# A change to a kernel

A Trainium2 kernel in raw Bass. Each change is traced through the code before it is run; then its result is given, and at the end why.

## The inputs

From the reference program:

~~~python
kernel_name = 'mk_lm_tower_d1_tok_ids768_r4_644d17'
~~~

The reference program's inputs, by name, type and shape:

~~~text
x: int32 [32, 256]
L0_tok_embedding: float32 [8000, 192]
L0_tok_pos_enc: float32 [256, 192]
L0_tok_ln_g: float32 [4, 192]
L0_tok_ln_b: float32 [4, 192]
L0_tok_Win: float32 [4, 384, 192]
L0_tok_b_in: float32 [4, 384]
L0_tok_convw: float32 [4, 192, 4]
L0_tok_convb: float32 [4, 192]
L0_tok_Wd: float32 [4, 192, 192]
L0_tok_bd: float32 [4, 192]
L0_tok_WB: float32 [4, 192, 192]
L0_tok_bB: float32 [4, 192]
L0_tok_WC: float32 [4, 192, 192]
L0_tok_bC: float32 [4, 192]
L0_tok_Wout: float32 [4, 192, 192]
L0_tok_bout: float32 [4, 192]
L0_attn_wq: float32 [192, 192]
L0_attn_bq: float32 [192]
L0_attn_wk: float32 [192, 192]
L0_attn_bk: float32 [192]
L0_attn_wv: float32 [192, 192]
L0_attn_bv: float32 [192]
L0_attn_wo: float32 [192, 192]
L0_attn_bo: float32 [192]
L0_ffn_weight_t: int8 [192, 192]
L0_ffn_bias: float32 [192]
~~~

## The kernel

This version passes the check below. Parts that the changes do not touch are left out, as marked.

~~~python
from contextlib import ExitStack
import numpy as np
import concourse.bass as bass
from concourse import mybir
F32 = mybir.dt.float32
I32 = mybir.dt.int32
U32 = mybir.dt.uint32
BF16 = mybir.dt.bfloat16
ALU = mybir.AluOpType
ACT = mybir.ActivationFunctionType
AX = mybir.AxisListType.X
P = 128
D = 192
HI, LO = 128, 64
S = 256
CT = 4
# ... lines 17 to 21 left out
EPS = 1e-5
# ... lines 23 to 30 left out
def wait(eng, sem, value):
    if isinstance(value, int) and value <= 0:
        return
    eng.wait_ge(sem, value)
def build(nc, tokens, embedding, pos_enc, w_uv_d, w_z_d, w_o_d, gain_d, vec_d, bout, w_qkv_d, b_qkv_d, w_out_d,
          b_out_d, w_ffn_d, b_ffn_d, rope_d, out):
    L = w_uv_d.shape[1]
    V = embedding.shape[0]
    NT = tokens.shape[0]
    NCH = NT // CT
    ITEMS = L * NCH
    FIRST = 4
    with ExitStack() as ctx:
        def sb(name, shape, dt=F32):
            return ctx.enter_context(nc.sbuf_tensor(name, shape, dt))
        def ps(name):
            return ctx.enter_context(nc.psum_tensor(name, [P, 2, 512], F32))
        def sem(name):
            return ctx.enter_context(nc.semaphore(name))
        vec = sb("vec", [P, L, 2, NV])
        gain = sb("gain", [P, L, 3, 2])
        bo_row = sb("bo_row", [P, L, D])
        pos = sb("pos", [P, 2, D])
        ident = sb("ident", [P, P])
        ones = sb("ones", [P, 1])
        const = sb("const", [P, 3, CT])
# ... lines 57 to 60 left out
        w_out = sb("w_out", [P, 2, D])
        b_out = sb("b_out", [P, D])
        w_ffn_words = sb("w_ffn_words", [P, 2, D // 4], I32)
        w_ffn = sb("w_ffn", [P, 2, D], BF16)
        b_ffn = sb("b_ffn", [P, D])
# ... lines 66 to 71 stand in the diff
        idx = sb("idx", [P, NT], I32)
        rows_memory = ctx.enter_context(ExitStack())
        raw_qkv = rows_memory.enter_context(nc.sbuf_tensor("raw_qkv", [P, 4, CT * D], F32))[:, 0:3, 0:3 * D]
        layers_memory = ctx.enter_context(ExitStack())
        def sa(name, shape, dt=F32):
# ... lines 77 to 79 left out
        gain_rows = sa("gain_rows", [P, 2, P])
# ... lines 81 to 84 left out
        xs = sa("xs", [P, CT, 2 * D], F32R)
# ... lines 86 to 91 left out
        w_o = sa("w_o", [P, L, 2, D])
        stats = sa("stats", [P, CT, 6])
        mv = sa("mv", [P, CT, 2])
        lnt = sa("lnt", [P, 3, CT])
        rstd = sa("rstd", [P, 2, CT])
# ... lines 97 to 111 left out
        ysb = sa("ysb", [P, 2, CT])
# ... lines 113 to 148 left out
        s_zero = sem("s_zero")
# ... lines 150 to 152 left out
        s_idx = sem("s_idx")
        base_by_act = sem("base_by_act")
        base_by_dve = sem("base_by_dve")
        s_base = [sem(f"s_base{k}") for k in range(2)]
        s_first = [sem(f"s_first{k}") for k in range(FIRST)]
# ... lines 158 to 163 stand in the diff
        sums_ready = sem("sums_ready")
        means_done = sem("means_done")
        w_centred = sem("w_centred")
        w_biased = sem("w_biased")
        w_rounded = sem("w_rounded")
        w_split = sem("w_split")
        mean_spread = sem("mean_spread")
# ... lines 171 to 190 left out
        uc_ready = sem("uc_ready")
# ... lines 192 to 221 left out
        def items_of(t, n):
            return t[:, n * CT * D:(n + 1) * CT * D].rearrange("p (b d) -> p b d", b=2)
        positions = pos[:].rearrange("p h d -> p (h d)")[:, None, :].broadcast_to([P, 2, 2 * D])
        def tile_of(c, k):
            return bass.ds((c * CT + k) * D, D)
        def steps(eng, step, fetches=False):
            LEAD = 6
            for l in range(L):
                for k in range(NCH if fetches and l == 0 else LEAD):
                    m = l * NCH + k
                    step(lambda lag, m=m: item(m - lag), l, k)
# ... lines 233 to 235 left out
                with eng.Fori(0, (last - LEAD) // 2) as j:
                    for s in range(2):
                        base = LEAD + s
                        step(lambda lag, l=l, base=base, j=j: (
                            l * NCH + base - lag + 2 * j, l, base - lag + 2 * j, (base - lag) % 2), l, None)
                for m in range(l * NCH + last, (l + 1) * NCH):
                    step(lambda lag, m=m: item(m - lag), l, m - l * NCH)
            for m in range(ITEMS, ITEMS + 3):
                step(lambda lag, m=m: item(m - lag), L, m - ITEMS)
        def item(n):
            return (n, n // NCH, n % NCH, n % 2) if 0 <= n < ITEMS else None
        def first_of_layer(it):
# ... lines 248 to 253 stand in the diff
        QKV_COLS = ((0, 2 * D), (2 * D, 3 * D))
        def prepared(l, k, place):
            return l + 1 if k == place + (PREP_LATER if l == 0 else 0) and l + 1 < L else None
        SEQ = NT // 2
        LEAD2 = 10
# ... lines 259 to 280 left out
        def _(sp):
            sp.dma_start(tok_i[:], tokens).then_inc(s_tok, 16)
            sp.dma_start(pos[:], pos_enc.rearrange("(h p) d -> p h d", p=P)).then_inc(s_pos, 16)
            sp.dma_start(gain[:], gain_d).then_inc(s_w, 16)
            sp.dma_start(vec[:], vec_d).then_inc(s_w, 16)
            def layer_loads(l):
                wait(sp, w_split, 4 * l)
# ... lines 288 to 305 stand in the diff
            sp.dma_start(b_qkv[:], b_qkv_d.broadcast_to([P, 3 * D])).then_inc(s_w2, 16)
            sp.dma_start(b_out[:], b_out_d.broadcast_to([P, D])).then_inc(s_w2, 16)
            sp.dma_start(b_ffn[:], b_ffn_d.broadcast_to([P, D])).then_inc(s_w2, 16)
            sp.dma_start(rope[:], rope_d).then_inc(s_w2, 16)
            layer_loads(1)
            for n in range(10, NCH):
                base(n)
            sp.dma_start(raw_qkv, w_qkv_d).then_inc(s_w2, 16)
            for l in range(2, L):
                layer_loads(l)
            def step(at):
                it = at(3)
                if it is not None:
                    n, s = it
                    wait(sp, mt_saved, n + 1)
                    for j in range(2):
                        sp.dma_start(q_t[HS * j + AUG:HS * j + AUG + 1, s, :, :].bitcast(F32),
                                     mx_t[j * H // 2:(j + 1) * H // 2, s, :].bitcast(F32)).then_inc(mt_placed[s], 16)
                it = at(7)
                if it is not None:
                    n, s = it
                    wait(sp, y_ready, n + 1)
                    sp.dma_start(out.rearrange("b (k p) d -> b p k d", p=P)[n], y_out[:, s]).then_inc(s_out[s], 16)
            steps2(sp, step)
            for s in range(2):
                sp.wait_ge(s_out[s], 16 * SEQ // 2)
# ... lines 332 to 334 left out
        def _(pool):
            nc.gpsimd.memset(ident[:], 0.0).then_inc(s_ident, 1)
            pool.wait_ge(s_ident, 1)
            nc.gpsimd.affine_select(out=ident[:], in_=ident[:], compare_op=ALU.not_equal, fill=1.0, base=0,
                                    pattern=[[-1, P]], channel_multiplier=1).then_inc(s_ident, 1)
            nc.gpsimd.memset(ones[:], 1.0).then_inc(s_ones, 1)
            def fetch(n):
                s = n % 2
                if n < 2:
                    pool.wait_ge(base_by_act, n + 1)
                elif n < FIRST:
                    pool.wait_ge(base_by_dve, n - 1)
                else:
                    pool.wait_ge(s_base[s], 8 * (n - s - FIRST) + 16)
                    wait(pool, s_rows[s], 8 * CT * (n - s - FIRST))
                for k in range(CT):
                    row = n * CT + k
                    nc.gpsimd.indirect_dma_start(
# ... lines 353 to 365 stand in the diff
                for k in range(2):
                    nc.gpsimd.tensor_tensor(w_uv_rest[:, s, k, :], raw_uv[:, k, :], w_uv[:, s, k, :].bitcast(F32),
                                            ALU.subtract).then_inc(w_split, 1)
                for k in range(2):
                    nc.gpsimd.tensor_tensor(w_z_rest[:, s, k, :], raw_z[:, k, :], w_z[:, s, k, :].bitcast(F32),
                                            ALU.subtract).then_inc(w_split, 1)
            def weight_sums(l):
                pool.wait_ge(means_done, l)
                pool.wait_ge(s_layer[l], W_LAYER)
                for j in range(2):
                    nc.gpsimd.tensor_tensor(sums[:, j, :], raw_uv[:, 0, :],
                                            gain[:, l, 0, j:j + 1].broadcast_to([P, UV_COLS]), ALU.mult
                                            ).then_inc(sums_step, 1)
                    nc.gpsimd.tensor_tensor(sums_low[:, j, :], raw_uv[0:LO, 1, :],
                                            gain[0:LO, l, 1, j:j + 1].broadcast_to([LO, UV_COLS]), ALU.mult
# ... lines 381 to 386 left out
            def inverse_deviation(it):
                if it is None:
                    return
                n, l, c, s = it
                ve, y, a = lnt[:, 0, :], lnt[:, 1, :], lnt[:, 2, :]
                wait(pool, var_ready, n + 1)
                wait(pool, xs_ready, n - 1)
                nc.gpsimd.tensor_tensor(ve, mv[:, :, 1], const[:, 0, :], ALU.add).then_inc(ln_step, 1)
                wait(pool, ln_step, LN * n + 1)
                nc.gpsimd.tensor_tensor(y, ve, const[:, 1, :], ALU.pow).then_inc(ln_step, 1)
                wait(pool, ln_step, LN * n + 2)
                nc.gpsimd.tensor_tensor(a, y, y, ALU.mult).then_inc(ln_step, 1)
                wait(pool, ln_step, LN * n + 3)
                nc.gpsimd.tensor_tensor(a, a, ve, ALU.mult).then_inc(ln_step, 1)
                wait(pool, ln_step, LN * n + 4)
                nc.gpsimd.tensor_tensor(a, a, const[:, 1, :], ALU.mult).then_inc(ln_step, 1)
                wait(pool, ln_step, LN * n + 5)
                nc.gpsimd.tensor_tensor(a, a, const[:, 2, :], ALU.add).then_inc(ln_step, 1)
                wait(pool, ln_step, LN * n + 6)
                nc.gpsimd.tensor_tensor(rstd[:, s, :], y, a, ALU.mult).then_inc(rstd_ready, 1)
            def bias_rows(it):
# ... lines 408 to 417 stand in the diff
            def attention_constants():
                pool.wait_ge(uh_done, ITEMS)
                nc.gpsimd.memset(parts[:, :, :, :, :, AUG:HS].bitcast(F32), 0.0).then_inc(s_const, 1)
                nc.gpsimd.memset(v_aug[:, :, :, :, DH:2 * DH], 0.0).then_inc(s_const, 1)
                pool.wait_ge(s_const, 2)
# ... lines 423 to 425 left out
            def add_rows(n, bias, sem_):
                r = x[:, bass.ds(n * 2 * D, 2 * D)].rearrange("p (k d) -> p k d", d=D)
                nc.gpsimd.tensor_tensor(r, r, bias[:][:, None, :].broadcast_to([P, 2, D]), ALU.add).then_inc(sem_, 1)
            def inverse_deviation2(m):
                if isinstance(m, int) and m >= SEQ + 6:
# ... lines 431 to 433 left out
                wait(pool, xn1_ready, min(m, SEQ) if isinstance(m, int) else m)
                wait(pool, xn2_ready, m - 6)
                nc.gpsimd.tensor_tensor(ve, mv2[:, :, 1], const[:, 0, :], ALU.add).then_inc(ln2_step, 1)
                wait(pool, ln2_step, LN * m + 1)
                nc.gpsimd.tensor_tensor(y, ve, const[:, 1, :], ALU.pow).then_inc(ln2_step, 1)
# ... lines 439 to 443 left out
                nc.gpsimd.tensor_tensor(a, a, const[:, 1, :], ALU.mult).then_inc(ln2_step, 1)
                wait(pool, ln2_step, LN * m + 5)
                nc.gpsimd.tensor_tensor(a, a, const[:, 2, :], ALU.add).then_inc(ln2_step, 1)
# ... lines 447 to 452 left out
            def round_rows2(it):
# ... lines 454 to 456 left out
                nc.gpsimd.tensor_tensor(xs1[:, s, :, 0:D], x[:, bass.ds(n * 2 * D, 2 * D)].rearrange("p (k d) -> p k d", d=D),
                                        rstd2[:, 0:2][:, :, None].broadcast_to([P, 2, D]), ALU.mult
                                        ).then_inc(xs1_rounded, 1)
            def rotate(it, t):
# ... lines 461 to 464 left out
                for i in range(2):
                    nc.gpsimd.tensor_tensor(rot[:, 0, :, i, :], w[:, :, 1 - i, :],
                                            rope[:, 1, t, i, :][:, None, :].broadcast_to([P, 2 * H, R]), ALU.mult)
                nc.gpsimd.tensor_tensor(rot[:, 1], w,
                                        rope[:, 0, t][:, None, :, :].broadcast_to([P, 2 * H, 2, R]),
                                        ALU.mult).then_inc(roped, 1)
                wait(pool, roped, 4 * n + 2 * t + 1)
                nc.gpsimd.tensor_tensor(w, rot[:, 0], rot[:, 1], ALU.add).then_inc(roped, 1)
            def low_parts(s, t):
                for o, at_ in ((0, DH), (1, 2 * DH)):
                    last = nc.gpsimd.tensor_tensor(
                        parts[:, s, t, o, :, at_:at_ + DH],
# ... lines 477 to 484 stand in the diff
                bias_rows(at(0))
                if (to := prepared(l, k, PREP_SUMS)) is not None:
                    weight_sums(to)
                if (to := prepared(l, k, PREP_SPLIT)) is not None:
                    split_weights(to)
                if l == L and k == 0:
# ... lines 491 to 494 left out
                elif l == L and k == 1:
# ... lines 496 to 501 left out
                elif l == L and k == 2:
# ... lines 503 to 510 left out
            def step2(at):
# ... lines 512 to 517 left out
                if it is not None:
# ... lines 519 to 521 left out
                    nc.gpsimd.tensor_tensor(
                        v_aug[:, s, :, :, 0:DH], v_rows[:, s].rearrange("p k (h d) -> p k h d", d=DH),
                        b_qkv[:, 2 * D:3 * D].rearrange("p (h d) -> p h d", d=DH)[:, None].broadcast_to([P, 2, H, DH]),
# ... lines 525 to 547 left out
        def _(pe):
            pe.wait_ge(s_ident, 2)
            pe.wait_ge(s_tokstep, 4)
            nc.tensor.transpose(B_ZH[:, 0:NT], tok_n[:], ident[0:NT, 0:NT]).then_inc(s_tokT, 1)
            pe.wait_ge(s_ones, 1)
            pe.wait_ge(s_identr, 1)
            def means(l):
                pe.wait_ge(s_layer[l], W_LAYER)
                pe.wait_ge(gain_spread, 2)
                nc.tensor.matmul(B_VH[:, 0:UV_COLS], gain_rows[:, 0, :], raw_uv[:, 0, :], start=True, stop=False)
                nc.tensor.matmul(B_VH[:, 0:UV_COLS], gain_rows[0:LO, 1, :], raw_uv[0:LO, 1, :], start=False, stop=True)
# ... lines 559 to 564 left out
            def means_of_sums(l):
                pe.wait_ge(mean_spread, 1)
                pe.wait_ge(sums_ready, 2 * l)
                nc.tensor.matmul(B_ZCL[:, 0:UV_COLS], gain_rows[:, 0, :], sums[:, 0, :], start=True, stop=True)
# ... lines 569 to 572 left out
            def uv_product(l, col, out):
# ... lines 574 to 576 left out
                for k, (w, r) in enumerate(passes):
                    last = nc.tensor.matmul(out[:], w, r[:], start=(k == 0), stop=(k == len(passes) - 1))
                return last
            def z_product(l, col, b, out):
# ... lines 581 to 583 left out
                for k, (w, r) in enumerate(passes):
                    last = nc.tensor.matmul(out[:], w, r[:, b, :], start=(k == 0), stop=(k == len(passes) - 1))
                return last
            def b_low_product(l, s, out):
                for b in range(2):
# ... lines 589 to 591 left out
                    for k, (w, r) in enumerate(passes):
                        last = nc.tensor.matmul(out[:, 0:S], w, r[:, s, q], start=(b == 0 and k == 0),
                                                stop=(b == 1 and k == len(passes) - 1))
                return last
            def uv(it):
                if it is None:
# ... lines 598 to 604 stand in the diff
                wait(pe, sv_ready, n)
                uv_product(l, UV_V, B_VH).then_inc(uv_done, 1)
                wait(pe, x_updated, n - 2)
                uv_product(l, UV_H, B_UH).then_inc(uh_done, 1)
            def z_c(it, centred):
# ... lines 610 to 615 stand in the diff
                wait(pe, decay_ready, n)
                if centred is not None:
                    pe.wait_ge(w_centred, 3 * (centred + 1))
                    pe.wait_ge(w_biased, 2 * centred + 1)
                z_product(l, Z_LC, s, B_ZCL).then_inc(z_done, 1)
            def transposes(it):
# ... lines 622 to 626 left out
                for g in range(3):
                    if g == 2:
                        wait(pe, hc_step, 2 * (n - 2) - 1)
                    for k in range(CT):
                        last = nc.tensor.transpose(B_T[g][:, k * P:(k + 1) * P].bitcast(F32R),
                                                   xs[:, k, g * P:(g + 1) * P], identr[:])
                last.then_inc(t_done, 1)
            def rows(it):
                if it is None:
# ... lines 636 to 642 stand in the diff
                def out(k, y):
                    return B_O[k // 2][:, 2 * D + k % 2:2 * D + k % 2 + 1] if y else (
                        B_O[k // 2][:, (k % 2) * D:(k % 2 + 1) * D])
                def high(k):
                    return slice(k * P, (k + 1) * P)
                def low(k):
                    return slice((k % 2) * P, (k % 2 + 1) * P)
                for k in range(CT):
                    if k == 2:
                        wait(pe, dh_ready, ahead(n, 2))
                    nc.tensor.matmul(out(k, False), sv_h[:, s, high(k)], w_o[:, l, 0, :], start=(k % 2 == 0), stop=False,
                                     skip_group_check=True)
                wait(pe, hc_step, 2 * (n + 1))
                for k in range(CT):
                    nc.tensor.matmul(out(k, True), hc_h[:, high(k)], ones[:, 0:1], start=False, stop=False,
                                     skip_group_check=True)
                for k in (0, 2, 1, 3):
                    nc.tensor.matmul(out(k, False), sv_l[half(k // 2), s, low(k)], w_o[half(k // 2), l, 1, :],
# ... lines 661 to 673 left out
            def qkv_mean(part):
                lo, hi = QKV_COLS[part]
                pe.wait_ge(s_w2, W2_ALL)
                pe.wait_ge(mean_spread, 1)
                nc.tensor.matmul(B_ZCL[:, 0:hi - lo], gain_rows[:, 0, :], raw_qkv[:, 0, lo:hi], start=True, stop=False)
                nc.tensor.matmul(B_ZCL[:, 0:hi - lo], gain_rows[0:LO, 1, :], raw_qkv[0:LO, 1, lo:hi], start=False,
# ... lines 680 to 746 left out
            def turn_max(it):
# ... lines 748 to 751 left out
                for t in range(2):
                    last = nc.tensor.transpose(B_MT[0:H, t * P:(t + 1) * P], mx[:, s, t, :], ident[:])
                last.then_inc(mt_done, 1)
            X1_PARTS = [(t_, g_) for t_ in range(2) for g_ in range(3)]
            def turn_x1(it, second):
# ... lines 757 to 760 left out
                for k, (t_, g_) in enumerate(X1_PARTS[4:] if second else X1_PARTS[:4]):
# ... lines 762 to 764 left out
            def qkv_product(t_, cols, dst):
                passes = ((0, w_qkv[:, 0, cols]), (1, w_qkv[:, 1, cols]), (2, w_qkv[:, 2, cols]),
                          (0, w_qkv_rest[:, 0, cols]), (1, w_qkv_rest[:, 1, cols]))
                for k, (g_, w) in enumerate(passes):
# ... lines 769 to 783 left out
            def turn_back(it, t):
# ... lines 785 to 788 left out
                for g in range(3):
                    last = nc.tensor.transpose(B_OR[t][:, g * P:(g + 1) * P], o_t[:, g * S + t * P:g * S + (t + 1) * P],
                                               ident[:])
                last.then_inc(or_done, 1)
            def turn_o(it):
# ... lines 794 to 797 left out
                rows_turned(o_rows, B_OTT, ident[:]).then_inc(ott_done, 1)
# ... lines 799 to 820 left out
            def step(at, l, k):
                first = l == L and k == 2
                uv(at(2))
                if l == L - 1 and k in QKV_CENTRE:
# ... lines 825 to 842 left out
                if l == L - 1 and k in QKV_MEANS:
# ... lines 844 to 849 left out
            def step2(at):
                early = isinstance(at(None), int) and at(None) == EARLY
                if early:
                    rows(item(ITEMS - 1))
                    pe.wait_ge(v_saved, 1)
                    pe.wait_ge(inp_step, 2 * ITEMS)
                elif isinstance(at(None), int) and at(None) == EARLY + 2:
                    pe.wait_ge(x_updated, ITEMS)
                for g in range(6):
# ... lines 859 to 862 left out
                    elif g == 5:
# ... lines 864 to 870 left out
                    elif g == 3:
# ... lines 872 to 875 left out
                    elif g == 4:
# ... lines 877 to 889 left out
                    elif g == 1:
                        emptied(at, 3, mt_saved, 1, 1)
                        project_qk(at(1), 0)
                    elif g == 2:
                        emptied(at, 5, o_ready, 2, 1)
                        project_qk(at(1), 1)
                    elif g == 3:
                        emptied(at, 5, o_ready, 2, 2)
                        project_v(at(1))
                    elif g == 5:
                        emptied(at, 5, x1_ready, 1, 1)
                        feed_forward(at(7))
            steps2(pe, step2)
# ... lines 903 to 908 stand in the diff
                act.activation(items_of(x, n), positions, ACT.Identity).then_inc(base_by_act, 1)
            act.wait_ge(s_w, 32)
            act.wait_ge(s_pad, 2)
            act.wait_ge(s_nbd, 1)
            def round_weights(l):
# ... lines 914 to 939 left out
            def first_tap(it, part):
# ... lines 941 to 943 left out
                if part:
                    wait(act, uc_ready, n - 1)
# ... lines 946 to 953 left out
            def decay(it):
                if it is None:
                    return
                n, l, c, s = it
                wait(act, zh_done, n + 1)
                wait(act, scan_step, 2 * (n - 1))
                act.activation(dc_h[:, s], B_ZH[:].rearrange("p (b t) -> p b t", b=2), ACT.Sigmoid, scale=-1.0,
                               bias=v(l, 0, V_BD)).then_inc(dh_ready, 1)
                wait(act, z_done, n + 1)
                for b in range(2):
                    act.activation(dc_l[half(b), s], B_ZCL[0:LO, b * S:(b + 1) * S], ACT.Sigmoid, scale=-1.0,
                                   bias=v(l, 1, V_BD)[0:LO])
                wait(act, hc_step, 2 * (n - 1))
                for b in range(2):
                    last = act.activation(cb_l[half(b), s], B_ZCL[LO:P, b * S:(b + 1) * S], ACT.Identity,
                                          bias=v(l, 1, V_BC)[LO:P])
                last.then_inc(decay_ready, 1)
            def save_turned(it):
                if it is None:
                    return
                n, l, c, s = it
                wait(act, t_done, n + 1)
                wait(act, uh_done, n)
                for g in range(3):
                    last = act.activation(ht[g][:], B_T[g][:], ACT.Identity)
                last.then_inc(ht_ready, 1)
            def round_rows(it):
                if it is None:
                    return
                n, l, c, s = it
                wait(act, rstd_ready, n + 1)
                wait(act, t_done, n)
                for k in range(CT):
                    last = act.activation(xs[:, k, 0:D], x[:, tile_of(c, k)], ACT.Identity, scale=rstd[:, s, k:k + 1])
                last.then_inc(xs_rounded, 1)
            def round_uc(it):
                if it is None:
                    return
                n, l, c, s = it
                wait(act, taps, 6 * n + 5)
                wait(act, c_done, n - 1)
                for b in range(2):
                    last = act.activation(ucr_l[half(b), s, b * S:(b + 1) * S], uc_l[half(b), s], ACT.Identity)
                last.then_inc(uc_rounded, 1)
                wait(act, taps, 6 * n + 6)
                act.activation(ucr_h[:, s, :], uc_h[:, s].rearrange("p b t -> p (b t)"), ACT.Identity
                               ).then_inc(uc_rounded, 1)
            def gates(it):
                if it is None:
                    return
                n, l, c, s = it
                wait(act, uv_done, n + 1)
                wait(act, o_done, n - 1)
                for b in range(2):
                    last = act.activation(sv_l[half(b), s, :], B_UVL[LO:P, b * S:(b + 1) * S], ACT.Sigmoid,
                                          bias=v(l, 1, V_BV)[LO:P])
# ... lines 1010 to 1015 stand in the diff
                act.activation(dst[0:LO, S:2 * S], src[0:LO, S:2 * S], ACT.Identity).then_inc(done, 1)
            def save_x1(n, second):
                wait(act, t1_done, 2 * n + (2 if second else 1))
                parts_ = h1_t[:].rearrange("p t g r -> p (t g r)")
                act.activation(parts_[:, 4 * P:6 * P] if second else parts_[:, 0:4 * P],
# ... lines 1021 to 1059 left out
                n, s = it
                wait(act, av_done, 3 * (n + 1))
                act.activation(o_t[:, 0:2 * S], B_OT[:], ACT.Identity)
                act.activation(o_t[:, 2 * S:3 * S], B_OT2[:, 0:S], ACT.Identity).then_inc(ot_saved, 1)
            def step(at, l, k):
                save_u(at(2), 1)
# ... lines 1066 to 1076 stand in the diff
                    act.wait_ge(qkv_centred, 6)
                    for p in range(3):
                        act.activation(w_qkv[:, p, :], raw_qkv[:, p, :], ACT.Identity).then_inc(qkv_rounded, 1)
                if l == L and k == 0:
                    act.wait_ge(s_w2, W2_ALL)
                    act.activation(w_ffn[:, 0, :], w_ffn_words[:, 0, :].bitcast(I8), ACT.Identity)
                    act.activation(w_ffn[0:LO, 1, :], w_ffn_words[0:LO, 1, :].bitcast(I8), ACT.Identity)
                    act.activation(identb[:], ident[:], ACT.Identity).then_inc(s_identb, 1)
                elif l == L and k == 2:
# ... lines 1086 to 1091 left out
            def step2(at):
                early = isinstance(at(None), int) and at(None) == EARLY
# ... lines 1094 to 1096 left out
                elif isinstance(at(None), int) and at(None) == EARLY + 2:
                    act.wait_ge(x_updated, ITEMS)
                for g in range(6):
# ... lines 1100 to 1111 left out
                    elif g == 3:
# ... lines 1113 to 1115 left out
                    elif g == 4:
# ... lines 1117 to 1119 left out
        def _(dve):
# ... lines 1121 to 1131 left out
            nc.vector.tensor_copy(idx[:], B_ZH[:, 0:NT]).then_inc(s_idx, 1)
# ... lines 1133 to 1136 left out
            def spread_gain():
                for k in range(2):
                    nc.vector.tensor_scalar(gain_rows[:, k, :], gain[:, 0, k, 0:1].broadcast_to([P, P]), 1.0 / D, None,
                                            ALU.mult).then_inc(gain_spread, 1)
            def centre_weights(l):
# ... lines 1142 to 1151 left out
                    last = nc.vector.tensor_tensor(b, b, bank[rows, UV_COLS + g:UV_COLS + g + 1], ALU.add)
                last.then_inc(w_biased, 1)
                dve.wait_ge(w_biased, 2 * l + 1)
                for part, rows in ((0, whole), (1, low)):
                    b = v(l, part, V_CB)[rows]
# ... lines 1157 to 1167 stand in the diff
            def centre_qkv(part):
                lo, hi = QKV_COLS[part]
                dve.wait_ge(qkv_means, part + 1)
                for p in range(3):
                    nc.vector.tensor_tensor(raw_qkv[:, p, lo:hi], raw_qkv[:, p, lo:hi], B_ZCL[:, 0:hi - lo],
# ... lines 1173 to 1178 left out
            def rows_there(it):
                if it is None:
                    return
                n, l, c, s = it
                if l == 0 and isinstance(n, int) and n < FIRST:
                    dve.wait_ge(s_first[n], 16 * CT)
                elif l == 0:
                    wait(dve, s_rows[s], 8 * CT * (n - s - FIRST) + 16 * CT)
                wait(dve, x_updated, n - NCH + 1 if l > 0 else 0)
                wait(dve, var_ready, n)
            def statistics(it):
                if it is None:
                    return
                n, l, c, s = it
                for k in range(CT):
                    last = nc.vector.bn_stats(stats[:, k, :], x[:, tile_of(c, k)])
                last.then_inc(stats_done, 1)
            def statistics_there(it):
                if it is None:
                    return
                n, l, c, s = it
                wait(dve, stats_done, n + 1)
                wait(dve, rstd_ready, n)
            def variance(it):
                if it is None:
                    return
                n, l, c, s = it
                for k in range(CT):
                    last = nc.vector.bn_aggr(mv[:, k, :], stats[:, k, :])
                last.then_inc(var_ready, 1)
            def rest_of_rows(it):
                if it is None:
                    return
                n, l, c, s = it
                wait(dve, xs_rounded, n + 1)
                for k in range(CT):
                    last = nc.vector.scalar_tensor_tensor(out=xs[:, k, D:2 * D], in0=x[:, tile_of(c, k)],
                                                          scalar=rstd[:, s, k:k + 1], in1=xs[:, k, 0:D].bitcast(F32),
                                                          op0=ALU.mult, op1=ALU.subtract)
                last.then_inc(xs_ready, 1)
            def other_taps(it, ks):
                if it is None:
                    return
                n, l, c, s = it
                for k in ks:
                    for part in (1, 0):
                        if k == 0:
                            wait(dve, tap_first_l if part else tap_first_h, n + 1)
                        else:
                            wait(dve, taps, 6 * n + 2 * (k - 1) + 2 - part)
                        uk = u_l[:, k:k + S] if part else u_h[:, :, k:k + S]
                        uc = uc_l[:, s] if part else uc_h[:, s]
                        nc.vector.scalar_tensor_tensor(out=uc, in0=uk, scalar=v(l, part, V_W0 + k), in1=uc,
                                                       op0=ALU.mult, op1=ALU.add).then_inc(taps, 1)
            def rest_of_uc(it, part):
                if it is None:
                    return
                n, l, c, s = it
                wait(dve, uc_rounded, 2 * n + 2 - part)
                if part == 0:
                    nc.vector.tensor_tensor(ucr_r[:, s, :], uc_h[:, s].rearrange("p b t -> p (b t)"),
                                            ucr_h[:, s, :].bitcast(F32), ALU.subtract).then_inc(uc_ready, 1)
                else:
                    for b in range(2):
                        q = slice(b * S, (b + 1) * S)
                        nc.vector.tensor_tensor(ucr_l[half(1 - b), s, q], uc_l[half(b), s],
                                                ucr_l[half(b), s, q].bitcast(F32), ALU.subtract)
            def recurrence(it):
# ... lines 1247 to 1252 stand in the diff
                wait(dve, b_done, n + 1)
                nc.vector.scalar_tensor_tensor(out=inp_h[:], in0=B_BH[:].rearrange("p (b t) -> p b t", b=2),
                                               scalar=v(l, 0, V_BB), in1=uc_h[:, s], op0=ALU.add,
# ... lines 1256 to 1261 stand in the diff
                for b in range(2):
                    last = nc.vector.tensor_tensor_scan(out=hs_h[:, b, :], data0=dc_h[:, s, b, :], data1=inp_h[:, b, :],
                                                        initial=0.0, op0=ALU.mult, op1=ALU.add)
                last.then_inc(scan_step, 1)
            def recurrence_rest(it):
                if it is None:
                    return
                n, l, c, s = it
                wait(dve, inp_step, 2 * n + 2)
                nc.vector.tensor_tensor_scan(out=hs_l[:], data0=dc_l[:, s], data1=inp_l[:], initial=0.0,
                                             op0=ALU.mult, op1=ALU.add).then_inc(scan_step, 1)
                wait(dve, c_done, n + 1)
                wait(dve, o_done, n)
                wait(dve, scan_step, 2 * n + 1)
                nc.vector.scalar_tensor_tensor(out=hc_h[:], in0=B_CH[:], scalar=v(l, 0, V_BC),
                                               in1=hs_h[:].rearrange("p b t -> p (b t)"), op0=ALU.add,
                                               op1=ALU.mult).then_inc(hc_step, 1)
                wait(dve, scan_step, 2 * n + 2)
                nc.vector.tensor_tensor(hc_l[:], cb_l[:, s], hs_l[:], ALU.mult).then_inc(hc_step, 1)
            def save_y(it):
                if it is None:
                    return
                n, l, c, s = it
                wait(dve, o_done, n + 1)
                for b in range(2):
                    last = nc.vector.tensor_copy(ysb[:, s, 2 * b:2 * b + 2], B_O[b][:, 2 * D:2 * D + 2])
                last.then_inc(y_copied, 1)
            def residual(it):
                if it is None:
                    return
                n, l, c, s = it
                wait(dve, x_biased, n + 1)
                wait(dve, y_copied, n + 1)
                for k in (2, 3, 0, 1):
                    xt = x[:, tile_of(c, k)]
                    last = nc.vector.scalar_tensor_tensor(out=xt, in0=B_O[k // 2][:, (k % 2) * D:(k % 2 + 1) * D],
                                                          scalar=ysb[:, s, k:k + 1], in1=xt, op0=ALU.mult, op1=ALU.add)
                last.then_inc(x_updated, 1)
            spread_gain()
# ... lines 1301 to 1312 stand in the diff
                        for k in range(2):
                            last = nc.vector.bn_stats(st2[:, k0 + k, :], x[:, rows_of(it[0], k)])
                last.then_inc(stats2_done, 1)
            def norm_variances(first, second):
                for it, k0 in ((first, 0), (second, 2)):
# ... lines 1318 to 1363 left out
            def normalise(it, t):
# ... lines 1365 to 1372 left out
                nc.vector.tensor_tensor(o_rows[:, t, :].rearrange("p (h d) -> p h d", d=DH), o[:, :, 0:DH],
                                        o_sum[:, t, :][:, :, None].broadcast_to([P, H, DH]), ALU.mult
# ... lines 1375 to 1383 left out
            def quantise(it, k):
# ... lines 1385 to 1390 left out
                elif k == 1:
# ... lines 1392 to 1414 left out
                wait(dve, xn1_ready, m)
                norm_variances(seq(m), None)
            def step(at, l, k):
                early = l == L and k is not None
                if (to := prepared(l, k, PREP_CENTRE)) is not None:
# ... lines 1420 to 1425 stand in the diff
                statistics_there(at(-1))
                if early and k == 0:
                    nc.vector.memset(mv2[:], 1.0).then_inc(var2_ready, 1)
                elif early and k == 1:
                    rest_of_rows2(0, seq(0))
                elif early:
                    rest_of_rows2(1, seq(1))
                other_taps(at(2), (0,))
                variance(at(-1))
                other_taps(at(2), (1, 2))
                rest_of_rows(at(0))
                save_y(at(4))
                rest_of_uc(at(2), 1)
                rest_of_uc(at(2), 0)
                residual(at(4))
                if early and k < 2:
                    norm_early(k)
                elif early:
                    dve.wait_ge(s_w2, W2_ALL)
                    save_qk(seq(0), 0)
                    recurrence_high(item(ITEMS - 1))
# ... lines 1447 to 1454 stand in the diff
            def step2(at):
                m, first, second = at(None), at(0), at(6)
                early = isinstance(m, int) and m == EARLY
                if early:
                    dve.wait_ge(x_updated, ITEMS - 1)
# ... lines 1460 to 1465 left out
                if norm:
# ... lines 1467 to 1469 left out
                    wait(dve, xn1_ready, min(m, SEQ) if isinstance(m, int) else m)
# ... lines 1471 to 1476 left out
                if early:
                    save_y(item(ITEMS - 1))
                    residual(item(ITEMS - 1))
# ... lines 1480 to 1548 left out
~~~

## The check

Each version is built for the chip and then run in the instruction-level simulator with its race detector on. The run must end, and the outputs must be finite and agree with the reference within bounds. A version can fail by a data race, a semaphore race, a deadlock, NaN or inf, wrong values, a read of memory that it has not written, or a refusal by the build. The simulator fills memory that was never written with NaN and refuses most reads of bytes that still belong to an earlier tile. The race detector takes semaphore waits and drains, with what follows from them, as order. Queue order serves between TensorE's matmuls and transposes, except in the row-tile case below; on another engine it does not order a compute instruction's write after an earlier compute instruction's read, whatever the distance. It also counts as data races, when nothing orders them, two engines on one PSUM bank and 32-partition quadrant, reads included; two matmuls from different row tiles of one tiling mode into one bank and quadrant; and two Pool instructions in which different Q7 cores both read or both write the same 16 partitions, the cores being counted from each operand's start partition. A wait on an engine's compute instruction covers its earlier compute instructions. Most reads of SBUF or PSUM bytes last written under another tensor's name are refused, padding included.

## Change 1, to the kernel above

~~~diff
--- before.py
+++ after.py
@@ -66,6 +66,7 @@
         rope = sb("rope", [P, 2, 2, 2, R])
         identb = sb("identb", [P, P], BF16)
         identr = sb("identr", [P, P], F32R)
+        table = sb("table", [P, 1])
         tok_i = sb("tok_i", [NT, P], I32)
         tok_f = sb("tok_f", [NT, P])
         tok_n = sb("tok_n", [NT, P])
@@ -158,6 +159,7 @@
         s_rows = [sem(f"s_rows{k}") for k in range(2)]
         s_pos = sem("s_pos")
         s_wo = sem("s_wo")
+        s_bo = [sem(f"s_bo{k}") for k in range(2)]
         s_layer = [sem(f"s_layer{l}") for l in range(L)]
         gain_spread = sem("gain_spread")
         sums_step = sem("sums_step")
@@ -248,6 +250,7 @@
             return isinstance(it[0], int) and it[2] == 0
         def ahead(n, k):
             return min(n + k, ITEMS) if isinstance(n, int) else n + k
+        OPENING = 4
         PREP_SUMS, PREP_MEANS, PREP_CENTRE, PREP_ROUND, PREP_SPLIT = 2, 3, 4, 5, 5
         PREP_LATER = 10
         QKV_MEANS, QKV_CENTRE, QKV_ROUND, QKV_SPLIT = (3, 4), (4, 5), 14, 15
@@ -288,18 +291,21 @@
                 sp.dma_start(raw_uv[:], w_uv_d[:, l]).then_inc(s_layer[l], 16)
                 sp.dma_start(raw_z[:], w_z_d[:, l]).then_inc(s_layer[l], 16)
             layer_loads(0)
-            for n in range(2):
-                sp.wait_ge(s_first[n], 16 * CT)
-            sp.dma_start(w_o[:], w_o_d).then_inc(s_wo, 16)
-            for i in range(L):
-                sp.dma_start(bo_row[:, i, :], bout[i:i + 1, :].broadcast_to([P, D])).then_inc(s_wo, 16)
             def base(n):
                 s = n % 2
                 wait(sp, xs_ready, n - 5)
                 wait(sp, s_base[s], 8 * (n - s - FIRST))
                 sp.dma_start(items_of(x, n), positions).then_inc(s_base[s], 16)
-            for n in range(FIRST, 10):
+            base(FIRST)
+            sp.wait_ge(s_first[1], 16 * CT)
+            sp.dma_start(bo_row[:, 0, :], bout[0:1, :].broadcast_to([P, D])).then_inc(s_bo[0], 16)
+            base(FIRST + 1)
+            sp.wait_ge(s_first[3], 16 * CT)
+            sp.dma_start(w_o[:], w_o_d).then_inc(s_wo, 16)
+            for n in range(FIRST + 2, 10):
                 base(n)
+            for i in range(1, L):
+                sp.dma_start(bo_row[:, i, :], bout[i:i + 1, :].broadcast_to([P, D])).then_inc(s_bo[1], 16)
             for k, (lo, hi) in enumerate(((0, P), (P, D))):
                 sp.dma_start(w_out[0:hi - lo, k, :], w_out_d[lo:hi]).then_inc(s_w2, 16)
                 sp.dma_start(w_ffn_words[0:hi - lo, k, :], w_ffn_d[lo:hi]).then_inc(s_w2, 16)
@@ -353,13 +359,8 @@
                         out=x[:, row * D:(row + 1) * D], out_offset=None, in_=embedding,
                         in_offset=bass.IndirectOffsetOnAxis(ap=idx[:, row:row + 1], axis=0),
                         compute_op=ALU.add).then_inc(s_first[n] if n < FIRST else s_rows[s], 16)
-            pool.wait_ge(s_idx, 1)
-            for n in range(FIRST):
-                fetch(n)
-                if n == 1:
-                    for k, value in enumerate((EPS, -0.5, 1.5)):
-                        nc.gpsimd.memset(const[:, k, :], value).then_inc(s_zero, 1)
-                    pool.wait_ge(s_zero, 3)
+            for k, value in enumerate((EPS, -0.5, 1.5)):
+                nc.gpsimd.memset(const[:, k, :], value).then_inc(s_zero, 1)
             def split_weights(l):
                 s = l % 2
                 pool.wait_ge(w_rounded, 5 * (l + 1))
@@ -408,10 +409,10 @@
                 if it is None:
                     return
                 n, l, c, s = it
-                if n == 0 if isinstance(n, int) else False:
-                    pool.wait_ge(s_wo, 16 * (1 + L))
+                if first_of_layer(it) and l < 2:
+                    pool.wait_ge(s_bo[l], 16 * (L - 1 if l else 1))
                 wait(pool, xs_ready, n + 1)
-                wait(pool, uc_ready, n - 1)
+                wait(pool, uc_ready, n if isinstance(n, int) and n < OPENING else n - 1)
                 rows = x[:, bass.ds(c * CT * D, CT * D)].rearrange("p (k d) -> p k d", d=D)
                 nc.gpsimd.tensor_tensor(rows, rows, bo_row[:, l, :][:, None, :].broadcast_to([P, CT, D]),
                                         ALU.add).then_inc(x_biased, 1)
@@ -477,8 +478,21 @@
                         qk_rows[:, s, t, o * D:(o + 1) * D].rearrange("p (h d) -> p h d", d=DH),
                         parts[:, s, t, o, :, 0:DH].bitcast(F32), ALU.subtract)
                 last.then_inc(parts_ready, 1)
+            pool.wait_ge(s_idx, 1)
+            fetch(0)
+            fetch(1)
+            pool.wait_ge(s_zero, 3)
             inverse_deviation(item(0))
+            fetch(2)
             def step(at, l, k):
+                if l == 0 and k < OPENING:
+                    inverse_deviation(at(-1))
+                    if k < 2:
+                        fetch(k + 3)
+                    bias_rows(at(0))
+                    if k >= 2:
+                        fetch(k + 3)
+                    return
                 if l == 0 and FIRST <= k + 3 < NCH:
                     fetch(k + 3)
                 inverse_deviation(at(-1))
@@ -598,7 +612,7 @@
                     return
                 n, l, c, s = it
                 if first_of_layer(it):
-                    pe.wait_ge(w_split, 4 * (l + 1))
+                    pe.wait_ge(w_split, 4 * l + 2)
                 wait(pe, ht_ready, n + 1)
                 wait(pe, sv_l_ready, n)
                 uv_product(l, UV_L, B_UVL).then_inc(ul_done, 1)
@@ -610,6 +624,8 @@
                 if it is None:
                     return
                 n, l, c, s = it
+                if first_of_layer(it):
+                    pe.wait_ge(w_split, 4 * (l + 1))
                 wait(pe, uc_ready, n + 1)
                 wait(pe, x_updated, n - 1)
                 z_product(l, Z_H, s, B_ZH).then_inc(zh_done, 1)
@@ -636,7 +652,7 @@
                     return
                 n, l, c, s = it
                 if first_of_layer(it) and l == 0:
-                    pe.wait_ge(s_wo, 16 * (1 + L))
+                    pe.wait_ge(s_wo, 16)
                 wait(pe, sv_ready, n + 1)
                 wait(pe, x_updated, n)
                 wait(pe, tap_first_h, ahead(n, 3))
@@ -903,6 +919,7 @@
         @block.scalar
         def _(act):
             act.wait_ge(s_ident, 2)
+            act.activation(table[:], ident[:, 0:1], ACT.Sigmoid)
             act.activation(identr[:], ident[:], ACT.Identity).then_inc(s_identr, 1)
             act.wait_ge(s_pos, 16)
             for n in range(2):
@@ -1010,6 +1027,7 @@
                 last.then_inc(sv_l_ready, 1)
                 act.activation(sv_h[:, s, :], B_VH[:], ACT.Sigmoid, bias=v(l, 0, V_BV)).then_inc(sv_ready, 1)
             round_weights(0)
+            round_rows(item(0))
             def turned(src, dst, t_sem, n, done):
                 wait(act, t_sem, n + 1)
                 act.activation(dst[:, 0:S], src[:, 0:S], ACT.Identity)
@@ -1066,11 +1084,19 @@
                 first_tap(at(2), 1)
                 save_u(at(2), 0)
                 first_tap(at(2), 0)
-                decay(at(3))
-                save_turned(at(1))
-                round_rows(at(0))
-                round_uc(at(2))
-                gates(at(2))
+                if l == 0 and k is not None and k <= OPENING:
+                    save_turned(at(1))
+                    decay(at(3))
+                    gates(at(2))
+                    round_uc(at(2))
+                    if k > 0:
+                        round_rows(at(0))
+                else:
+                    decay(at(3))
+                    save_turned(at(1))
+                    round_rows(at(0))
+                    round_uc(at(2))
+                    gates(at(2))
                 if (to := prepared(l, k, PREP_ROUND)) is not None:
                     round_weights(to)
                 if l == L - 1 and k == QKV_ROUND:
@@ -1157,11 +1183,12 @@
                     last = nc.vector.scalar_tensor_tensor(out=b, in0=v(l, part, V_BU)[rows], scalar=v(l, part, V_W3)[rows],
                                                           in1=b, op0=ALU.mult, op1=ALU.add)
                 last.then_inc(w_biased, 1)
-            def split_weights():
+            def split_uv():
                 dve.wait_ge(w_rounded, 5)
                 for k in range(2):
                     nc.vector.tensor_tensor(w_uv_rest[:, 0, k, :], raw_uv[:, k, :], w_uv[:, 0, k, :].bitcast(F32),
                                             ALU.subtract).then_inc(w_split, 1)
+            def split_z():
                 for k in range(2):
                     nc.vector.tensor_tensor(w_z_rest[:, 0, k, :], raw_z[:, k, :], w_z[:, 0, k, :].bitcast(F32),
                                             ALU.subtract).then_inc(w_split, 1)
@@ -1247,6 +1274,9 @@
                 recurrence_high(it)
                 recurrence_rest(it)
             def recurrence_high(it):
+                recurrence_products(it)
+                recurrence_scan(it)
+            def recurrence_products(it):
                 if it is None:
                     return
                 n, l, c, s = it
@@ -1256,6 +1286,10 @@
                                                op1=ALU.mult).then_inc(inp_step, 1)
                 nc.vector.scalar_tensor_tensor(out=inp_l[:], in0=B_BL[:, 0:S], scalar=v(l, 1, V_BB), in1=uc_l[:, s],
                                                op0=ALU.add, op1=ALU.mult).then_inc(inp_step, 1)
+            def recurrence_scan(it):
+                if it is None:
+                    return
+                n, l, c, s = it
                 wait(dve, inp_step, 2 * n + 1)
                 wait(dve, decay_ready, n + 1)
                 wait(dve, hc_step, 2 * n)
@@ -1301,12 +1335,17 @@
             dve.wait_ge(s_pos, 16)
             for n in range(2, FIRST):
                 nc.vector.tensor_copy(items_of(x, n), positions).then_inc(base_by_dve, 1)
-            rows_there(item(0))
-            statistics(item(0))
-            statistics_there(item(0))
-            variance(item(0))
+            def measure(n):
+                rows_there(item(n))
+                statistics(item(n))
+                statistics_there(item(n))
+                variance(item(n))
+            measure(0)
             centre_weights(0)
-            split_weights()
+            split_uv()
+            rest_of_rows(item(0))
+            measure(1)
+            split_z()
             def norm_statistics(first, second):
                 for it, k0 in ((first, 0), (second, 2)):
                     if it is not None:
@@ -1420,6 +1459,30 @@
                     centre_weights(to)
                 if l == L - 1 and k in QKV_CENTRE:
                     centre_qkv(QKV_CENTRE.index(k))
+                if l == 0 and k is not None and k <= OPENING:
+                    if k == 0:
+                        nc.vector.memset(gain_rows[:], 1.0 / D).then_inc(mean_spread, 1)
+                        measure(2)
+                    other_taps(at(2), (0, 1, 2))
+                    rest_of_uc(at(2), 1)
+                    rest_of_uc(at(2), 0)
+                    if k == 1:
+                        rest_of_rows(at(0))
+                    elif k == 2:
+                        measure(3)
+                        rest_of_rows(at(0))
+                    elif k == 3:
+                        recurrence_products(item(0))
+                        rest_of_rows(at(0))
+                        recurrence_scan(item(0))
+                        recurrence_rest(item(0))
+                        measure(4)
+                    elif k == 4:
+                        save_y(at(4))
+                        residual(at(4))
+                        rest_of_rows(at(0))
+                        measure(5)
+                    return
                 rows_there(at(-1))
                 recurrence(at(4))
                 statistics(at(-1))
@@ -1447,8 +1510,6 @@
                     save_qk(seq(0), 1)
                     recurrence_rest(item(ITEMS - 1))
                     save_v(seq(0))
-                if l == 0 and k == PREP_SUMS:
-                    nc.vector.memset(gain_rows[:], 1.0 / D).then_inc(mean_spread, 1)
                 if l == L - 1 and k == QKV_SPLIT:
                     split_qkv()
             steps(dve, step)
~~~

### Trace

1. Hunks in order.
- SBUF `table` [P,1] is added, as are two semaphores `s_bo` and the constant `OPENING = 4`.
- SP: bases 4 and 5 move ahead, `bo_row` row 0 goes to `s_bo[0]`, `w_o` alone to `s_wo`, and rows 1..L-1 to `s_bo[1]`. The waits on `s_first` change.
- Pool: the `const` memsets come first. `bias_rows` gets new waits. The fetches interleave with `inverse_deviation`. Steps 0..3 get their own order.
- PE: `uv` waits `4*l+2`, `z_c` waits `4*(l+1)`, `rows` waits `s_wo` 16.
- ACT: a dummy Sigmoid into `table`, `round_rows(item(0))` hoisted, and steps 0..4 reordered.
- DVE: `split_weights` and `recurrence_high` are each cut in two, `measure` is introduced, steps 0..4 get their own order, and the `gain_rows` memset moves from the end of step 2 to step 0.

2. `table`: the Sigmoid reads `ident[:, 0:1]` after `s_ident` 2, when Pool's affine_select has finished. No printed line reads `table`. It is an SBUF-to-SBUF ACTIVATE, and growth is a few bytes.

3. `s_bo`: for l=0 the wait is 16*1, met only by the one DMA on `s_bo[0]`. For l=1 it is 16*(L-1), the total of all DMAs on `s_bo[1]`, so no partial count can satisfy it. The DMA page warns about sharing one semaphore among DMAs in flight; waiting for the total avoids that. Layers 2 and up follow on the same Pool queue after that wait. `s_wo` now has one 16 increment, and both printed waits on the old `16 * (1 + L)` are changed.

4. SP order: does it block on its own consumers? `base(4)` and `base(5)` compute thresholds of 0 or less and go at once. `s_first[1]` needs `fetch(1)`, which needs only `s_idx` and `base_by_act`. `s_first[3]` needs `fetch(3)` in Pool step 0, after `inverse_deviation(item(1))`, hence `var_ready` 2 from `measure(1)`. That needs `centre_weights(0)`, `split_uv` and `rest_of_rows(item(0))`, whose loads SP issued earlier in `layer_loads(0)`. None needs `w_o` or base 6, so SP proceeds.

5. Prologue chain. DVE `measure(0)` gives `var_ready` 1. Pool, after `s_zero` 3, gives `rstd_ready` 1. ACT after `round_weights(0)` runs `round_rows(item(0))`, giving `xs_rounded` 1. DVE `rest_of_rows(item(0))` gives `xs_ready` 1. `measure(1)` waits `var_ready` 1 before rewriting `stats` and `rstd_ready` 1 before rewriting `mv`, so both single buffers are ordered. `const` is written before any read.

6. Coverage of each item on DVE. `measure`: 0 and 1 in the prologue, 2 in step 0, 3 in step 2, 4 in step 3, 5 in step 4, and 6 by the normal step 5. `rest_of_rows`: 0 in the prologue, 1..4 in steps 1..4, 5 normally. Recurrence: item 0 in step 3, item 1 as `at(4)` in step 5. `save_y` and `residual` of item 0 fall in step 4. ACT `round_rows`: 0 hoisted, `if k > 0` covers 1..4. Nothing is doubled or lost.

7. Pool `bias_rows(n)` now waits `uc_ready` n for n<4, that is DVE step n+1: a possible cycle?
- Pool step 1 runs `inverse_deviation(item(2))` and `fetch(4)`, then `bias_rows(1)` waits `xs_ready` 2 and `uc_ready` 1. DVE reaches `rest_of_uc` of item 0 in step 2, needing `measure(2)` (fetch 2 and `rstd_ready` 2, both earlier) and ACT step 2 through `round_uc`; none needs later Pool work.
- Pool step 2 runs `inverse_deviation(item(3))` on `var_ready` 4 from DVE step 2. `bias_rows(2)` then needs `uc_ready` 2 from DVE step 3, before `rest_of_rows(3)`. `fetch(5)` follows, and `measure(5)` is only in DVE step 4.
- Pool step 3: `inverse_deviation(item(4))` needs `var_ready` 5 from the end of DVE step 3. `bias_rows(3)` needs `uc_ready` 3 from DVE step 4, whose taps do not depend on it. `residual(item(0))` needs only `x_biased` 1.
- Step 4 is normal: `fetch(7)` needs `s_base[1]` at 8*2+16=32, from `base(5)` and `base(7)`.
No cycle appears.

8. ACT step 4 order is `save_turned(3)`, `decay(1)`, `gates(2)`, `round_uc(2)`, `round_rows(4)`. Suspicion: `rows(0)` waits `dh_ready` 2 from `decay(1)`, which now stands behind `save_turned(3)` and hence transposes of item 3. If PE issued `rows(0)` before those transposes, this would hang. PE's step body is partly left out. The printed `wait(pe, hc_step, 2 * (n - 2) - 1)` in `transposes` would be redundant had `rows(n-3)`, which waits `hc_step` 2(n-2), come before it; this supports transposes first, though it does not prove it. `transposes(3)` needs `hc_step` 1 from DVE step 3 and `xs_ready` 4 from `rest_of_rows(3)`, which precedes `recurrence_scan` there. Both are available.

9. `gates(2)` waits `o_done` 1, so `rows(0)` must finish before `round_uc(2)`. `rows(0)` needs `tap_first_h` 3 and `dh_ready` 2 (earlier on ACT in that step), `hc_step` 2 (DVE step 3) and `s_wo` 16. None needs `uc_rounded` 5 or 6. DVE step 4 then receives `uc_rounded` and goes on.

10. DVE step 3: are `b_done` 1, `c_done` 1 and `decay_ready` 1 obtainable before `measure(4)`? In the old order `transposes(3)` already depended on `hc_step` 1 and so on those products of item 0; PE must issue them ahead of it. They need `uc_ready` 1 and `w_split` 4, both from earlier DVE work. ACT step 3 does `save_turned(2)` before `decay(0)`; `transposes(2)` has a non-positive `hc_step` threshold. In `recurrence_products`, item 1's overwrite of `inp_h` and `inp_l` follows the `scan_step` 1 and 2 waits in `recurrence_rest(0)`.

11. `w_split`: increments are still four per layer. `uv` of layer 0 at 2 has its two `w_uv_rest` writes. A z product reading `w_z_rest` ahead of `z_c`'s wait would still need `uc_ready` 1, and `split_z` is earlier on DVE. `raw_z` is reloaded only after `w_split` 4. For layer 1, 6 needs all four DVE increments and Pool's two uv increments.

12. The `gain_rows` memset now comes early: has PE finished `means(0)`? DVE has run `centre_weights(0)`, which consumes all those sums; its `means_done` wait is in left-out lines. It must see the sums in `B_VH` and the bias columns to be right, so the matmuls reading `gain_rows` are complete. `mean_spread` still gets its single increment.

13. Fori trips: `k` is None there, and the DVE and ACT tests check for that. Pool compares `k < OPENING` only at l=0, where its old code already used `k + 3`. The early returns skip no preparation, since that falls at k=12 and later in layer 0.

14. Weighing: no certain fault found. The riskiest place is ACT's `save_turned` ahead of `decay` with PE order partly hidden; the `hc_step` wait in `transposes` supports it. The riskiest access is the early `gain_rows` memset, closed by `centre_weights(0)` before it. The forecast is a pass, with deadlock the chief alternative.

Verdict before the run: it passes the check (chance of passing: 77 in 100).

### Result

The version failed with a data race.

~~~text
RaceCondition: Single-core race (core 0)
READ(pos) without proper synchronization with prior op WRITE(pos) that updates s_pos to 16, but this READ only waited on s_pos >= 0. Both are SDMA packets (numbered per (queue, engine) ring, over the whole run, in the order their producers registered them): prior is packets on HWDGE queue of SP (qSPDynamicHW) engines 0,1,2,3,4,5,6,7,8,9,10,11,12,13,14,15 (#1 on engine 0); current is packets on HWDGE queue of SP (qSPDynamicHW) engines 0,1,2,3,4,5,6,7,8,9,10,11,12,13,14,15 (#6 on engine 0): same ring (engine 0), but no packet from #1 up to (not including) #6 carries DMB, and a bit on the later p [cut]
Prior Instruction I-53 :  SP DMACopy out=[dt.float32@pos_set:[[384, 128], [192, 2], [1, 192]]] in=[dt.float32@pos_dram_set:[[192, 128], [24576, 2], [1, 192]]] queue=qSPDynamicHW mode=Copy oob_is_err=True cce_op=AluOpType.bypass single_packet=False ant_dge_precooked=True  update:S[s_pos]+=16
Current Instruction I-58 :  SP DMACopy out=[dt.float32@x_set+3072:[[12288, 128], [384, 2], [1, 384]]] in=[dt.float32@pos_set:[[384, 128], [0, 2], [1, 384]]] queue=qSPDynamicHW mode=Copy oob_is_err=True cce_op=AluOpType.bypass single_packet=False ant_dge_precooked=False  update:S[s_base0]+=16
~~~

## Trying a fix

The READ is I-58, a DMA from `pos` to offset 3072 of `x`: 4 * 768, so item 4, issued by `base(FIRST)`. The WRITE is I-53, the load of `pos`, which adds 16 to `s_pos`; SP had waited for 0. The message is cut after naming packets #1 and #6 of one ring, and one ring does not order a read after an earlier write. Formerly SP first waited on `s_first[0]` and `s_first[1]`, whose fetches follow `base_by_act` and so ACT's `s_pos` wait. The change put `base(FIRST)` ahead of any `s_first` wait, and its own thresholds, -1 and 0, emit none. SP needs `s_pos` 16 before its first base copy. Placed there, the wait also covers every later base; ACT and DVE already have theirs.

~~~diff
--- before.py
+++ after.py
@@ -297,4 +297,5 @@
                 wait(sp, s_base[s], 8 * (n - s - FIRST))
                 sp.dma_start(items_of(x, n), positions).then_inc(s_base[s], 16)
+            sp.wait_ge(s_pos, 16)
             base(FIRST)
             sp.wait_ge(s_first[1], 16 * CT)
~~~

The full count of 16 on `s_pos` comes from the single load of `pos`, so all its data has landed before any base copy reads it. That load is issued earlier on SP and depends on no other engine, so the wait cannot close a cycle; `layer_loads(0)` is already issued ahead of it. No memory or count changes. The remaining risk is a second fault in the reordered opening steps, chiefly where PE's order stands in left-out lines. Chance of passing: 83 in 100.

The patched version passed the check.

The pass confirms that the missing `s_pos` wait was the fault and that no second one stood behind it in the check; the patched version was not run on a chip. The patch cures the race: `base(FIRST)` now starts only once `pos` has landed. It gives up only the overlap of that copy with the load it reads. The rest of the change stays.

## Why change 1 failed

The deciding rule is on the DMA page of the Trainium skill: one queue does not order a DMA's read after an earlier DMA's write, and only the full completion count shows that the first one's data has landed. A chip is exposed too: the copy could read stale `pos` into `x`. Whether one would show it is not run.

The trace in hindsight. Step 4 went wrong: "`base(4)` and `base(5)` compute thresholds of 0 or less and go at once." The arithmetic is right for both, but only `base(4)` goes at once: `base(5)` stands behind `sp.wait_ge(s_first[1], 16 * CT)`, which carries the `s_pos` order to it. The arithmetic was used only to exclude deadlock. It was never asked who writes `positions`, the DMA's source. Step 1 noted that the `s_first` waits change, and step 4 checked the new ones for blocking, not what the old ones protected.

Step 14 named ACT's order the riskiest place, the `gain_rows` memset the riskiest access and deadlock the chief alternative; the moved DMA read was not listed. The patched version keeps the ACT order and the early memset and passes, so neither fails there.

To carry over. When a wait is removed or a DMA moved above it, list every buffer the DMA reads or writes, and for each earlier write to it find the wait on the issuing engine that orders the DMA after that write, direct or through a chain; standing later on the same queue does not.
